# A change to a kernel

A Trainium2 kernel in raw Bass. Each change is traced through the code before it is run; then its result is given, and at the end why.

## The inputs

The reference program's inputs, by name, type and shape:

~~~text
x: float32 [16, 128, 128]
ctx_1024: float32 [16, 128, 128]
L0_xattn_Wq: float32 [16, 128, 64]
L0_xattn_Wk: float32 [16, 128, 64]
L0_xattn_Wv: float32 [16, 128, 64]
L0_xattn_Wo: float32 [1024, 128]
L0_ffn_w_gate: float32 [352, 128]
L0_ffn_w_up: float32 [352, 128]
L0_ffn_w_down: float32 [128, 352]
L1_xattn_Wq: float32 [128, 1024]
L1_xattn_Wk: float32 [128, 1024]
L1_xattn_Wv: float32 [128, 1024]
L1_xattn_Wk_ip: float32 [128, 1024]
L1_xattn_Wv_ip: float32 [128, 1024]
L1_xattn_Wo: float32 [1024, 128]
L1_xattn_bo: float32 [128]
L1_ffn_rw1: float32 [128, 512]
L1_ffn_rb1: float32 [512]
L1_ffn_rw2: float32 [512, 8]
L1_ffn_rb2: float32 [8]
L1_ffn_w1: float32 [8, 128, 512]
L1_ffn_b1: float32 [8, 512]
L1_ffn_w2: float32 [8, 512, 128]
L1_ffn_b2: float32 [8, 128]
~~~

## The kernel

This version passes the check below. Parts that the changes do not touch are left out, as marked.

~~~python
from contextlib import ExitStack
import concourse.bass as bass
from concourse import mybir
ALU = mybir.AluOpType
ACT = mybir.ActivationFunctionType
AX_X = mybir.AxisListType.X
F32 = mybir.dt.float32
F32R = mybir.dt.float32r
I32 = mybir.dt.int32
U32 = mybir.dt.uint32
P = 128
B, S, D = 16, 128, 128
H, HD = 16, 64
INNER = H * HD
PAIR = 2
GROUPS = B // PAIR
HB = 4
BLOCKS = H // HB
STEPS = BLOCKS * 2
# ... lines 20 to 24 left out
E, HID, TOPK = 8, 512, 2
KT_HID = HID // P
QUAD = 4
QUADS = B // QUAD
# ... lines 29 to 32 left out
FFN_REST = (2 * PAIR * FF + 2 * 3 * PAIR * FF // QB + 4 * PAIR * D + 4 * FF + len(FT) * D
            + PAIR * FF + PAIR * len(FT) * S + 2 * 8) - E * KT_HID * D
L1_W = {"Wq": 0, "Wk": 1024, "Wv": 2048, "Wk_ip": 3072, "Wv_ip": 4096}
L1_COLS = 5 * 1024
MOE_COLS = HID + E * HID
def build_program(nc, x, ctx_in, L0_Wq, L0_Wk, L0_Wv, L0_Wo, w_gate, w_up, w_down,
                  L1_Wq, L1_Wk, L1_Wv, L1_Wk_ip, L1_Wv_ip, L1_Wo, L1_bo,
                  rw1, rb1, rw2, rb2, w1, b1, w2, b2, out):
    keep = ExitStack()
    def sem(name):
        return keep.enter_context(nc.semaphore(name))
    def sbuf(name, shape, dt=F32, mem=None):
        return (mem or keep).enter_context(nc.sbuf_tensor(name, shape, dt))
    def psum_banks(names, mem):
        return [mem.enter_context(nc.psum_tensor(n, [P, 512], F32)) for n in names]
    with keep:
        x_sb = sbuf("x_sb", [P, B, D])
        ctxT_hi = sbuf("ctxT_hi", [P, GROUPS, S, PAIR], F32R)
        ctxT_lo = sbuf("ctxT_lo", [P, GROUPS, S, PAIR], F32R)
        xnT_hi = sbuf("xnT_hi", [P, B, S], F32R)
        xnT_lo = sbuf("xnT_lo", [P, B, S], F32R)
        ident = sbuf("ident", [P, P])
        minus_half = sbuf("minus_half", [P, B])
# ... lines 56 to 59 left out
        fsq = sbuf("fsq", [P, PAIR, D])
        fz = sbuf("fz", [P, PAIR, D])
        ones_row = sbuf("ones_row", [1, P])
        iota_e = sbuf("iota_e", [P, E])
        mem = ExitStack()
        Wo = [sbuf("Wo0", [P, INNER // P, D], F32, mem), None]
        l0_hi = sbuf("l0_hi", [P, 3, INNER], F32R, mem)
        l0_lo = sbuf("l0_lo", [P, 3, INNER], F32R, mem)
        causal = sbuf("causal", [P, S], F32, mem)
        mem.close()
        moe_hi = sbuf("moe_hi", [P, MOE_COLS], F32R)
        moe_lo = sbuf("moe_lo", [P, MOE_COLS], F32R)
# ... lines 72 to 79 stand in the diff
        rb2_bc = sbuf("rb2_bc", [P, E])
        b2_sb = sbuf("b2_sb", [E, D])
        mem = ExitStack()
        NQ = PAIR * FF
        q_xn = sbuf("q_xn", [P, NQ], F32, mem)
        q_c = sbuf("q_c", [P, NQ], F32, mem)
        q_scale = [sbuf(f"q_scale{i}", [P, 3, NQ // QB], F32, mem) for i in range(2)]
        fx = sbuf("fx", [P, PAIR, D], F32, mem)
        fy = sbuf("fy", [P, PAIR, D], F32, mem)
# ... lines 89 to 92 left out
        dnT = sbuf("dnT", [P, len(FT), D], F32, mem)
        over = ExitStack()
        fw_raw = sbuf("fw_raw", [P, 2, len(FT), P], F32, over)
        dw_raw = sbuf("dw_raw", [P, FF], F32, over)
        over.close()
        silu_h = sbuf("silu_h", [P, PAIR, FF], F32, mem)
        hqT = sbuf("hqT", [P, PAIR, len(FT), S], F32, mem)
# ... lines 100 to 105 stand in the diff
        stats = sbuf("stats", [P, B, 6], F32, mem)
        mean_var = sbuf("mean_var", [P, B, 2], F32, mem)
        w_raw = [sbuf(f"w_raw{i}", [P, INNER], F32, mem) for i in range(3)]
        ctx_sb = sbuf("ctx_sb", [P, B, D], F32, mem)
        xn_sb = [sbuf(f"xn_sb{i}", [P, QUAD, D], F32, mem) for i in range(2)]
        mem.close()
        mem = ExitStack()
# ... lines 113 to 116 left out
        probs = [sbuf(f"probs{i}", [P, HB, S], F32, mem) for i in range(2)]
        probsT = [sbuf(f"probsT{i}", [P, HB, S], F32, mem) for i in range(4)]
        headsT = sbuf("headsT", [P, PAIR, TILES, S], F32, mem)
        st_hi = [sbuf(f"st_hi{i}", [P, PAIR, S], F32R, mem) for i in range(2)]
        st_lo = [sbuf(f"st_lo{i}", [P, PAIR, S], F32R, mem) for i in range(2)]
        neg_max = sbuf("neg_max", [P, 4, 2, HB], F32, mem)
        sums = sbuf("sums", [P, 4, 2, HB], F32, mem)
# ... lines 124 to 130 stand in the diff
        idx_f = sbuf("idx_f", [P, B, TOPK], F32, mem)
# ... lines 132 to 139 stand in the diff
        mem.close()
        mem = ExitStack()
        ps_scores = psum_banks(["ps_s0", "ps_s1"], mem)
        ps_proj = psum_banks(["ps_j0", "ps_j1"], mem)
        ps_pT, ps_heads = psum_banks(["ps_t", "ps_h"], mem)
        pf = psum_banks(["pf0", "pf1"], mem)
        mem.close()
        mem = ExitStack()
# ... lines 148 to 153 stand in the diff
        s_w0 = [sem(f"w0_loaded{i}") for i in range(3)]
        s_big1 = sem("l1_raw_loaded")
        s_small = sem("small_loaded")
        s_const = sem("constants")
        s_split0_hi = sem("l0_hi_ready")
        s_split0_lo = sem("l0_lo_ready")
        s_ctxp = sem("ctx_transposed")
        s_ctx_hi = sem("ctx_hi_ready")
        s_ctx_lo = sem("ctx_lo_ready")
        s_split1 = sem("l1_split")
        s_fz = sem("ffn_pad_zeroed")
        s_fw = sem("ffn_w_loaded")
        s_bigm = sem("moe_raw_loaded")
# ... lines 167 to 172 stand in the diff
            def rebase(self, n):
                self.n = n
            def mark(self, ins):
                ins.then_inc(self.sem, 1)
                self.n = self.n + 1
            def need(self):
                self.eng.wait_ge(self.sem, self.n)
            def link(self, ins):
                ins.then_inc(self.sem, 1)
                self.n = self.n + 1
                self.eng.wait_ge(self.sem, self.n)
        def wait_pos(eng, s, n):
            if not isinstance(n, int) or n > 0:
                eng.wait_ge(s, n)
        def norm_sems(l):
            return {k: sem(f"norm{l}_{k}") for k in ("stats", "rstd", "xn", "xnT", "hi", "lo")}
        NS = {0: norm_sems(0)}
        norm_chain = [sem("norm0_chain")]
        def norm_stats(dve, l):
            chain_sem = norm_chain[l]
            for b in range(B):
                ins = nc.vector.bn_stats(stats[:, b, :], x_sb[:, b, :])
            ins.then_inc(chain_sem, 1)
            dve.wait_ge(chain_sem, 1)
            for b in range(B):
# ... lines 198 to 200 left out
            nc.vector.tensor_scalar(rstd[:, :], mean_var[:, :, 1], EPS, None, ALU.add).then_inc(NS[l]["stats"], 1)
        def norm_low(dve, l):
            with dve.Fori(0, QUADS // 2) as r:
                for j in range(2):
                    q = 2 * r + j
                    dve.wait_ge(NS[l]["hi"], q + 1)
                    nc.vector.tensor_tensor(xnT_lo[:, bass.ds(q * QUAD, QUAD), :],
                                            pn[j][:, :].rearrange("p (b s) -> p b s", b=QUAD),
                                            xnT_hi[:, bass.ds(q * QUAD, QUAD), :].bitcast(F32),
                                            ALU.subtract).then_inc(NS[l]["lo"], 1)
        def norm_gpsimd(pool, l):
# ... lines 212 to 214 left out
            nc.gpsimd.tensor_tensor(shift[:, :], mean_var[:, :, 0], rstd[:, :], ALU.mult).then_inc(NS[l]["rstd"], 1)
            pool.wait_ge(NS[l]["rstd"], 2)
            nc.gpsimd.tensor_scalar(shift[:, :], shift[:, :], -1.0, None, ALU.mult).then_inc(NS[l]["rstd"], 1)
        def norm_scalar(act, l):
            act.wait_ge(NS[l]["rstd"], 3)
            with act.Fori(0, QUADS // 2) as r:
                for j in range(2):
                    q = 2 * r + j
                    for b in range(QUAD):
                        ins = nc.scalar.activation(xn_sb[j][:, b, :], x_sb[:, bass.ds(q * QUAD + b, 1), :],
                                                   ACT.Identity, bias=shift[:, bass.ds(q * QUAD + b, 1)],
                                                   scale=rstd[:, bass.ds(q * QUAD + b, 1)])
                    ins.then_inc(NS[l]["xn"], 1)
                for j in range(2):
                    q = 2 * r + j
                    act.wait_ge(NS[l]["xnT"], q + 1)
                    nc.scalar.activation(xnT_hi[:, bass.ds(q * QUAD, QUAD), :],
                                         pn[j][:, :].rearrange("p (b s) -> p b s", b=QUAD),
                                         ACT.Copy).then_inc(NS[l]["hi"], 1)
        def norm_tensor(pe, l):
            def quad(q, j):
                pe.wait_ge(NS[l]["xn"], q + 1)
                wait_pos(pe, NS[l]["lo"], q - 1)
                for b in range(QUAD):
                    ins = nc.tensor.transpose(pn[j][:, b * S:(b + 1) * S], xn_sb[j][:, b, :], ident[:, :])
                ins.then_inc(NS[l]["xnT"], 1)
            for j in range(2):
                quad(j, j)
            with pe.Fori(1, QUADS // 2) as r:
                for j in range(2):
                    quad(2 * r + j, j)
        SS = {k: sem(k) for k in
              ("scores_ready", "masked", "shifted", "exp_ready", "sums_ready", "probs_ready", "pT_ready",
               "pT_copied", "heads_ready", "heads_copied", "out_ready", "x_updated", "q_ready", "k_ready",
               "v_ready", "q_copied", "k_copied", "v_copied", "ctx_staged", "max_ready", "sum_ready",
# ... lines 250 to 252 left out
        NG = 2 * GROUPS
# ... lines 254 to 287 left out
        def three_pass(pe, psum, w, w_cols, act_hi, act_lo, start=True, stop=True):
            hi, lo = w
            nc.tensor.matmul(psum, lo[:, w_cols], act_hi, start=start, stop=False)
            nc.tensor.matmul(psum, hi[:, w_cols], act_lo, start=False, stop=False)
            return nc.tensor.matmul(psum, hi[:, w_cols], act_hi, start=False, stop=stop)
        def trunk_tensor(pe):
            def project_q(m, g, hb, lay):
                wait_pos(pe, SS["k_copied"], m)
                bank = ps_proj[(3 * hb + 1) % 2]
# ... lines 297 to 301 left out
            def project_k(m, g, hb, lay):
                wait_pos(pe, SS["v_copied"], m - 1)
                bank = ps_proj[(3 * hb) % 2]
# ... lines 305 to 310 left out
            def project_v(m, G, hb, lay, last):
# ... lines 312 to 314 left out
                bank = ps_proj[(3 * hb) % 2]
# ... lines 316 to 324 left out
                ins.then_inc(SS["v_ready"], 1)
# ... lines 326 to 394 left out
            def step(G, g, s, lay, prev, first=False, last=False, nxt=None, f=None):
# ... lines 396 to 452 left out
                if s % 2 == 1 and (s >= 5 or not first) and s < STEPS + 4:
# ... lines 454 to 467 left out
                    ins.then_inc(SS["out_ready"], 1)
# ... lines 469 to 472 left out
        def trunk_scalar(act):
# ... lines 474 to 478 left out
            def copy_k(m, hb):
                act.wait_ge(SS["k_ready"], m + 1)
                nc.scalar.activation(KT[hb % 2][:, :, :, :],
                                     ps_proj[(3 * hb) % 2][:, :].rearrange("p (t s b) -> p t b s", t=TILES, b=PAIR),
                                     ACT.Copy).then_inc(SS["k_copied"], 1)
            def weights_slot(s):
                if s in (3, 5):
                    i = s // 2 - 1
                    act.wait_ge(SS["wT_ready"], i + 1)
                    nc.scalar.activation(guT_hi[:, i, :], pf[i][:, 0:FF], ACT.Copy).then_inc(SS["w_hi"], 1)
# ... lines 489 to 500 left out
            def high(g, bank, name):
                act.wait_ge(SS["t" + name], g + 1)
                nc.scalar.activation(xnT_hi[:, bass.ds(g * PAIR, PAIR), :],
                                     bank[:, 0:PAIR * S].rearrange("p (b s) -> p b s", b=PAIR),
                                     ACT.Copy).then_inc(SS["hi" + name], 1)
# ... lines 506 to 514 left out
            def slot(s, n, a, c, d):
                if s == 0 and a is not None:
                    act.wait_ge(SS["tA"], a + 1)
                    wait_pos(act, SS["up"], a)
                    nc.scalar.activation(fqT_hi[:, :, :].rearrange("p b s -> p (b s)"), pf[0][:, 0:PAIR * S],
                                         ACT.Copy).then_inc(SS["hiA"], 1)
                if s == 2 and c is not None:
                    for b in range(PAIR):
# ... lines 523 to 527 left out
                        nc.scalar.activation(hqT[0:FT[2][1], b, 2, :], pf[b][0:FT[2][1], 2 * S:3 * S],
                                             ACT.Copy).then_inc(SS["hT_copied"], 1)
# ... lines 530 to 537 left out
            def step(G, g, s, lay, prev, first=False, last=False, nxt=None, f=None):
# ... lines 539 to 545 left out
                if s < STEPS:
                    if par == 0 and (hb + 1 < BLOCKS or not last):
                        copy_k(m + 1, (hb + 1) % BLOCKS)
                    if par == 1:
                        act.wait_ge(SS["v_ready"], m + 1)
                        wait_pos(act, SS["heads_ready"], m - 1)
                        nc.scalar.activation(V[hb % 2][:, :, :].rearrange("p b d -> p (b d)"),
                                             ps_proj[(3 * hb) % 2][:, :], ACT.Copy).then_inc(SS["v_copied"], 1)
# ... lines 554 to 559 left out
                if (s >= 2 or not first) and s - 2 < STEPS:
                    act.wait_ge(SS["pT_ready"], n - 1)
                    wait_pos(act, SS["heads_ready"], G * BLOCKS + (s - 6) // 2 + 1)
                    nc.scalar.activation(probsT[(s - 2) % 4][:, :, :].rearrange("p h s -> p (h s)"),
                                         ps_pT[:, :], ACT.Copy).then_inc(SS["pT_copied"], 1)
                if s % 2 == 0 and (s >= 4 or not first) and s < STEPS + 4:
                    mr = G * BLOCKS + (s - 4) // 2
                    act.wait_ge(SS["heads_ready"], mr + 1)
                    wait_pos(act, SS["out_ready"], mr)
                    nc.scalar.activation(headsT[:, :, :, :].rearrange("p b t s -> p (b t s)"),
                                         ps_heads[:, :], ACT.Copy).then_inc(SS["heads_copied"], 1)
# ... lines 571 to 576 left out
        def trunk_vector(dve):
            chain, count = Chain(dve, "t_chain"), {}
            def update_x(mr, g):
                dve.wait_ge(SS["out_ready"], mr + 1)
                wait_pos(dve, SS["x_updated"], mr)
                xs = x_sb[:, bass.ds(g * PAIR, PAIR), :]
                nc.vector.tensor_tensor(xs, ps_heads[:, 0:PAIR * D].rearrange("p (b d) -> p b d", b=PAIR), xs,
                                        ALU.add).then_inc(SS["x_updated"], 1)
# ... lines 585 to 622 left out
            def weights_slot(s, part):
# ... lines 624 to 647 left out
                if (s, part) in ((4, 2), (6, 2)):
                    i = s // 2 - 2
                    dve.wait_ge(SS["w_hi"], i + 1)
                    nc.vector.tensor_tensor(guT_lo[:, i, :], pf[i][:, 0:FF], guT_hi[:, i, :].bitcast(F32),
                                            ALU.subtract).then_inc(SS["w_lo"], 1)
            def row_sums(which, xs):
                chain.mark(nc.vector.tensor_reduce(fmean[:, which, :], xs, AX_X, ALU.add))
            def center(which, dst, xs, name):
                chain.need()
                nc.vector.scalar_tensor_tensor(out=dst[:, :, :], in0=bc_d(fmean[:, which, :]), scalar=-1.0 / D,
                                               in1=xs, op0=ALU.mult, op1=ALU.add).then_inc(SS["center" + name], 1)
# ... lines 659 to 661 left out
            def low(g, bank, name):
                dve.wait_ge(SS["hi" + name], g + 1)
                nc.vector.tensor_tensor(xnT_lo[:, bass.ds(g * PAIR, PAIR), :],
                                        bank[:, 0:PAIR * S].rearrange("p (b s) -> p b s", b=PAIR),
                                        xnT_hi[:, bass.ds(g * PAIR, PAIR), :].bitcast(F32),
                                        ALU.subtract).then_inc(SS["lo" + name], 1)
# ... lines 668 to 673 left out
            def slot(s, part, n, a, c, d):
# ... lines 675 to 712 left out
                if a is not None and at == (0, 3):
                    dve.wait_ge(SS["hiA"], a + 1)
                    nc.vector.tensor_tensor(fqT_lo[:, :, :],
                                            pf[0][:, 0:PAIR * S].rearrange("p (b s) -> p b s", b=PAIR),
                                            fqT_hi[:, :, :].bitcast(F32), ALU.subtract).then_inc(SS["loA"], 1)
                if c is not None:
                    if at == (3, 2):
                        dve.wait_ge(SS["down"], c + 1)
                        nc.vector.tensor_tensor(x_of(c), pf[1][:, 0:PAIR * D].rearrange("p (b d) -> p b d", b=PAIR),
                                                x_of(c), ALU.add).then_inc(SS["x_ffn"], 1)
# ... lines 723 to 731 left out
                if d is not None:
                    if at == (4, 3):
                        dve.wait_ge(SS["x_updated"], (GROUPS + d + 1) * BLOCKS)
# ... lines 735 to 738 left out
                    if at == (6, 3):
                        scale_rows(d, 2, fz, "D").then_inc(SS["xnD"], 1)
# ... lines 741 to 764 left out
            def step(G, g, s, lay, prev, first=False, last=False, nxt=None, f=None):
# ... lines 766 to 783 left out
                if s < STEPS:
# ... lines 785 to 788 left out
                    if lay == 0:
                        nc.vector.tensor_tensor(sc[:, :, :], src,
                                                causal[:, :].rearrange("p (a s) -> p a s", a=1).broadcast_to([P, HB, S]),
                                                ALU.add).then_inc(SS["masked"], 1)
# ... lines 793 to 806 left out
                if s < STEPS:
                    dve.wait_ge(SS["max_ready"], n + 1)
                    for i, (k0, k1) in enumerate(SEGS[lay]):
                        ins = nc.vector.tensor_tensor(sc[:, :, k0:k1], src[:, :, k0:k1],
                                                      over_keys(neg_max[:, s % 4, i, :], k1 - k0), ALU.add)
                    ins.then_inc(SS["shifted"], 1)
                if (s >= 1 or not first) and s - 1 < STEPS:
                    dve.wait_ge(SS["sum_ready"], n)
                    nc.vector.reciprocal(rsums[:, p4, 0:len(SEGS[before]), :],
# ... lines 816 to 822 left out
        def trunk_gpsimd(pool):
            def stage(G, g, lay):
                for i, (k0, k1) in enumerate(SEGS[lay]):
                    for st, src in ((st_hi, ctxT_hi), (st_lo, ctxT_lo)):
                        ins = nc.gpsimd.tensor_copy(st[i][:, :, k0:k1],
                                                    src[:, bass.ds(g, 1), k0:k1, :].rearrange("p g s b -> p (g b) s"))
                ins.then_inc(SS["ctx_staged"], 1)
            def rstd_of(g, which, name):
                pool.wait_ge(SS["ms" + name], g + 1)
                nc.gpsimd.tensor_tensor(frstd[:, which, :], fms[:, which, :], eps_sb[:, :],
                                        ALU.add).then_inc(SS["rstd" + name], 1)
# ... lines 834 to 836 left out
            def slot(s, n, a, c, d):
# ... lines 838 to 841 left out
                if s == 6 and d is not None:
                    rstd_of(d, 2, "D")
            def step(G, g, s, lay, prev, first=False, last=False, nxt=None, f=None):
# ... lines 845 to 847 left out
                if (s >= 1 or not first) and s - 1 < STEPS:
# ... lines 849 to 851 left out
                    for i, (k0, k1) in enumerate(SEGS[prev if s == 0 else lay]):
                        ins = nc.gpsimd.tensor_tensor(probs[(s - 1) % 2][:, :, k0:k1], scores[r][:, :, k0:k1],
                                                      rsums[:, r, i, :].rearrange("p (h a) -> p h a", a=1)
                                                      .broadcast_to([P, HB, k1 - k0]), ALU.mult)
                    ins.then_inc(SS["probs_ready"], 1)
                if lay == 0:
                    hi, lo, loaded, n_loads, split, per = l1_hi, l1_lo, s_big1, 5, s_split1, L1_COLS // GROUPS
                else:
                    hi, lo, loaded, n_loads, split, per = moe_hi, moe_lo, s_bigm, 2, s_splitm, MOE_COLS // GROUPS
                s_copy, s_low = ((1, 3), (5, 6))[lay]
                if s == s_copy:
                    if isinstance(g, int) and g == 0:
                        pool.wait_ge(loaded, 16 * n_loads)
                        if lay == 1:
                            pool.wait_ge(SS["x_updated"], GROUPS * BLOCKS)
                    cols = bass.ds(g * per, per)
                    nc.gpsimd.tensor_copy(hi[:, cols], big_raw[:, cols]).then_inc(split, 1)
                if s == s_low:
                    cols = bass.ds(g * per, per)
                    pool.wait_ge(split, 2 * g + 1)
                    nc.gpsimd.tensor_tensor(lo[:, cols], big_raw[:, cols], hi[:, cols].bitcast(F32),
                                            ALU.subtract).then_inc(split, 1)
                if s == STEPS - 1 and not last:
                    pool.wait_ge(SS["v_ready"], (G + 1) * BLOCKS)
                    if nxt != lay:
                        for st in (st_hi, st_lo):
                            nc.gpsimd.memset(st[0][:, :, TEXT:S].bitcast(F32), 0.0)
                            nc.gpsimd.memset(st[1][:, :, 0:TEXT].bitcast(F32), 0.0)
                    stage(G + 1, 0 if nxt != lay else g + 1, nxt)
            stage(0, 0, 0)
# ... lines 882 to 889 stand in the diff
        def moe_tensor(pe, slot):
            pe.wait_ge(s_splitm, 2 * GROUPS)
            nb = E * KT_HID + KT_HID
            nc.tensor.transpose(pm_b[:, 0:nb], bias_rows[:, :], ident[0:nb, 0:nb]).then_inc(MS["bias"], 1)
            def router_tile(q, k):
                wait_pos(pe, MS["r_silu"], q * KT_HID + k - 1)
                three_pass(pe, pm_h[k % 2][:, :], (moe_hi, moe_lo), slice(k * P, (k + 1) * P),
                           xnT_hi[:, bass.ds(q * QUAD, QUAD), :],
                           xnT_lo[:, bass.ds(q * QUAD, QUAD), :]).then_inc(MS["rh"], 1)
            def router_logits(q, k):
                pe.wait_ge(MS["r_silu"], q * KT_HID + k + 1)
                if k == 0:
                    wait_pos(pe, MS["lg_copied"], q)
                for b in range(QUAD):
                    ins = nc.tensor.matmul(pm_l[:, b * E:(b + 1) * E], hidT[k][:, b, :], rw2_sb[:, k, :],
                                           start=(k == 0 and b == 0), stop=(k == KT_HID - 1), skip_group_check=True)
                ins.then_inc(MS["lg"], 1)
            for k in range(KT_HID):
                router_tile(0, k)
            slot(7, None, None, None, GROUPS - 1)
            pe.wait_ge(SS["x_updated"], NG * BLOCKS)
            for k in range(KT_HID):
                router_tile(1, k)
                router_logits(0, k)
            pe.wait_ge(SS["loD"], GROUPS)
            with pe.Fori(2, QUADS) as q:
                for k in range(KT_HID):
                    router_tile(q, k)
# ... lines 918 to 957 stand in the diff
            act.wait_ge(MS["bias"], 1)
            nc.scalar.activation(biasT[:, :], pm_b[:, 0:nb], ACT.Copy).then_inc(MS["bias_copied"], 1)
            act.wait_ge(MS["bias_copied"], 1)
            def router(q):
                for k in range(KT_HID):
                    act.wait_ge(MS["rh"], q * KT_HID + k + 1)
                    wait_pos(act, MS["lg"], (q - 1) * KT_HID + k + 1)
                    nc.scalar.activation(hidT[k][:, :, :].rearrange("p b s -> p (b s)"), pm_h[k % 2][:, :], ACT.Silu,
                                         bias=biasT[:, E * KT_HID + k:E * KT_HID + k + 1]).then_inc(MS["r_silu"], 1)
            router(0)
            slot(7, None, None, None, GROUPS - 1)
            with act.Fori(1, QUADS) as q:
                router(q)
            act.wait_ge(MS["lg"], QUADS * KT_HID)
            def experts(q, first=False):
                for e in range(E):
# ... lines 974 to 995 stand in the diff
                nc.vector.tensor_tensor(lq, pm_l[:, 0:QUAD * E].rearrange("p (b e) -> p b e", b=QUAD),
                                        rb2_bc[:, :].rearrange("p (a e) -> p a e", a=1).broadcast_to([P, QUAD, E]),
                                        ALU.add).then_inc(MS["lg_copied"], 1)
            dve.wait_ge(MS["lg_copied"], QUADS)
            for b in range(B):
                ins = nc.vector.max(top_val[:, b, :], logits[:, b, :])
            ins.then_inc(MS["top"], 1)
# ... lines 1003 to 1052 stand in the diff
            for q in range(QUADS):
                for b in range(QUAD):
                    ins = nc.tensor.transpose(pn[2 + q][:, b * S:(b + 1) * S], ctx_sb[:, q * QUAD + b, :], ident[:, :])
                ins.then_inc(s_ctxp, 1)
        def ctx_view(t, q):
            return t[:, q * 2:q * 2 + 2, :, :].rearrange("p g s b -> p g b s")
        def ctx_psum(q):
            return pn[2 + q][:, :].rearrange("p (g b s) -> p g b s", g=QUAD // PAIR, b=PAIR)
        def setup_scalar(act):
            for i in range(3):
                act.wait_ge(s_w0[i], 16)
                nc.scalar.activation(l0_hi[:, i, :], w_raw[i][:, :], ACT.Copy).then_inc(s_split0_hi, 1)
            for q in range(QUADS):
                act.wait_ge(s_ctxp, q + 1)
                nc.scalar.activation(ctx_view(ctxT_hi, q), ctx_psum(q), ACT.Copy).then_inc(s_ctx_hi, 1)
        def setup_vector(dve):
            for i in range(3):
                dve.wait_ge(s_split0_hi, i + 1)
                nc.vector.tensor_tensor(l0_lo[:, i, :], w_raw[i][:, :], l0_hi[:, i, :].bitcast(F32),
                                        ALU.subtract).then_inc(s_split0_lo, 1)
            for q in range(QUADS):
                dve.wait_ge(s_ctx_hi, q + 1)
# ... lines 1075 to 1080 stand in the diff
            sp.dma_start(ctx_sb[:, :, :], ctx_in.rearrange("b s d -> s b d")).then_inc(s_ctx, 16)
            for i, w in enumerate((L0_Wq, L0_Wk, L0_Wv)):
                sp.dma_start(w_raw[i][:, :].rearrange("d (h e) -> d h e", h=H),
                             w.rearrange("h d e -> d h e")).then_inc(s_w0[i], 16)
            sp.dma_start(Wo[0][:, :, :], L0_Wo.rearrange("(t p) n -> p t n", p=P)).then_inc(s_small, 16)
            sp.wait_ge(s_fz, 1)
            for i, w in enumerate((w_gate, w_up)):
                sp.dma_start(fw_raw[:, i, 0:2, :], w[0:2 * P, :].rearrange("(t p) n -> p t n", p=P)).then_inc(s_fw, 16)
                sp.dma_start(fw_raw[0:FT[2][1], i, 2, :], w[2 * P:FF, :]).then_inc(s_fw, 16)
            sp.dma_start(dw_raw[:, :], w_down).then_inc(s_fw, 16)
            for name, w in (("Wq", L1_Wq), ("Wk", L1_Wk), ("Wv", L1_Wv), ("Wk_ip", L1_Wk_ip), ("Wv_ip", L1_Wv_ip)):
                sp.dma_start(big_raw[:, L1_W[name]:L1_W[name] + INNER], w).then_inc(s_big1, 16)
            sp.dma_start(Wo[1][:, :, :], L1_Wo.rearrange("(t p) n -> p t n", p=P)).then_inc(s_small, 16)
            sp.dma_start(bias_rows[0:E * KT_HID, :], b1.rearrange("e (k p) -> (e k) p", p=P)).then_inc(s_small, 16)
            sp.dma_start(bias_rows[E * KT_HID:, :], rb1.rearrange("(k p) -> k p", p=P)).then_inc(s_small, 16)
            for bb in range(PAIR):
                sp.dma_start(bo2[:, bb, :], L1_bo.rearrange("(a n) -> a n", a=1)).then_inc(s_small, 16)
            sp.dma_start(rw2_sb[:, :, :], rw2.rearrange("(k p) e -> p k e", p=P)).then_inc(s_small, 16)
            sp.dma_start(rb2_bc[:, :], rb2.rearrange("(a e) -> a e", a=1).broadcast_to([P, E])).then_inc(s_small, 16)
            sp.dma_start(b2_sb[:, :], b2).then_inc(s_small, 16)
            sp.wait_ge(s_split1, 2 * GROUPS)
            sp.dma_start(big_raw[:, 0:HID], rw1).then_inc(s_bigm, 16)
            sp.dma_start(big_raw[:, HID:MOE_COLS].rearrange("d (e n) -> d e n", e=E),
# ... lines 1104 to 1114 stand in the diff
            nc.gpsimd.memset(ident[:, :], 0.0).then_inc(s_const, 1)
            nc.gpsimd.memset(fw_raw[:, :, 2, :], 0.0).then_inc(s_fz, 1)
            nc.gpsimd.memset(causal[:, :], 0.0)
            nc.gpsimd.memset(minus_half[:, :], -0.5)
            nc.gpsimd.memset(eps_sb[:, :], EPS)
            nc.gpsimd.memset(ones_row[:, :], 1.0)
            pool.wait_ge(s_const, 1)
            nc.gpsimd.affine_select(out=ident[:, :], in_=ident[:, :], compare_op=ALU.not_equal, fill=1.0,
                                    base=0, pattern=[[-1, P]], channel_multiplier=1).then_inc(s_const, 1)
            pool.wait_ge(s_const, 2)
            nc.gpsimd.iota(iota_e[:, :], pattern=[[1, E]], base=0, channel_multiplier=0,
# ... lines 1126 to 1129 left out
            pool.wait_ge(s_ctx_lo, QUADS)
            pool.wait_ge(NS[0]["lo"], QUADS)
            trunk_gpsimd(pool)
        @block.scalar
        def _(act):
# ... lines 1135 to 1137 left out
            act.wait_ge(NS[0]["lo"], QUADS)
            moe_scalar(act, trunk_scalar(act))
        @block.tensor
        def _(pe):
            setup_tensor(pe)
            norm_tensor(pe, 0)
            pe.wait_ge(NS[0]["lo"], QUADS)
            pe.wait_ge(s_ctx_lo, QUADS)
# ... lines 1146 to 1149 left out
        def _(dve):
# ... lines 1151 to 1155 left out
            dve.wait_ge(NS[0]["lo"], QUADS)
# ... lines 1157 to 1163 left out
_OUT = (B, S, D)
def kernel(**inputs):
# ... lines 1166 to 1171 left out
    for name in _INS:
        a = _np.ascontiguousarray(inputs[name])
        arrays[f"in_{name}_dram"] = a
        args.append(nc.dram_tensor(f"in_{name}_dram", a.shape, _mybir.dt.from_np(a.dtype), kind="ExternalInput").ap())
    args.append(nc.dram_tensor("out_dram", _OUT, _mybir.dt.float32, kind="ExternalOutput").ap())
# ... lines 1177 to 1179 left out
~~~

## The check

Each version is built for the chip and then run in the instruction-level simulator with its race detector on. The run must end, and the outputs must be finite and agree with the reference within bounds. A version can fail by a data race, a semaphore race, a deadlock, NaN or inf, wrong values, a read of memory that it has not written, or a refusal by the build. The simulator fills memory that was never written with NaN and refuses most reads of bytes that still belong to an earlier tile.

## Change 1, to the kernel above

~~~diff
--- before.py
+++ after.py
@@ -72,8 +72,13 @@
         Wo[1] = sbuf("Wo1", [P, INNER // P, D])
         bo2 = sbuf("bo2", [1, PAIR, D])
         big_raw = sbuf("big_raw", [P, L1_COLS])
-        l1_hi = sbuf("l1_hi", [P, L1_COLS], F32R)
-        l1_lo = sbuf("l1_lo", [P, L1_COLS], F32R)
+        mem = ExitStack()
+        l1_hi = sbuf("l1_hi", [P, L1_COLS], F32R, mem)
+        l1_lo = sbuf("l1_lo", [P, L1_COLS], F32R, mem)
+        mem.close()
+        w2_hi = sbuf("w2_hi", [P, E, KT_HID, D], F32R)
+        w2_lo = sbuf("w2_lo", [P, E, KT_HID, D], F32R)
+        hidT = [sbuf(f"hidT{i}", [P, QUAD, S]) for i in range(KT_HID)]
         bias_rows = sbuf("bias_rows", [E * KT_HID + KT_HID, P])
         biasT = sbuf("biasT", [P, E * KT_HID + KT_HID])
         rw2_sb = sbuf("rw2_sb", [P, KT_HID, E])
@@ -100,6 +105,8 @@
         mem.close()
         w2_sb = sbuf("w2_sb", [P, E, KT_HID, D], F32)
         ffn_rest = sbuf("ffn_rest", [P, FFN_REST])
+        gatesT = big_raw[0:E, 0:B * S].rearrange("e (b s) -> e b s", b=B)
+        gates_dram = nc.dram_tensor("gates_scratch", (E, B, S), F32, kind="Internal").ap()
         mem = ExitStack()
         shift = sbuf("shift", [P, B], F32, mem)
         rstd = sbuf("rstd", [P, B], F32, mem)
@@ -124,7 +131,12 @@
         rsums = sbuf("rsums", [P, 4, 2, HB], F32, mem)
         mem.close()
         mem = ExitStack()
-        hidT = [sbuf(f"hidT{i}", [P, QUAD, S], F32, mem) for i in range(KT_HID)]
+        hid_hi = [sbuf(f"hid_hi{i}", [P, QUAD, S], F32R, mem) for i in range(KT_HID)]
+        hid_lo = [sbuf(f"hid_lo{i}", [P, QUAD, S], F32R, mem) for i in range(KT_HID)]
+        gate_bc = sbuf("gate_bc", [P, E, QUAD, S], F32, mem)
+        gated = big_raw[:, B * S:B * S + QUAD * S]
+        gatesT_q = big_raw[0:E, B * S + QUAD * S:B * S + 2 * QUAD * S]
+        accT = sbuf("accT", [P, QUAD, S], F32, mem)
         logits = sbuf("logits", [P, B, E], F32, mem)
         top_val = sbuf("top_val", [P, B, E], F32, mem)
         top_idx = sbuf("top_idx", [P, B, E], U32, mem)
@@ -132,8 +144,6 @@
         gate_p = sbuf("gate_p", [P, 4, B], F32, mem)
         pick = sbuf("pick", [P, TOPK, B, E], F32, mem)
         gates = sbuf("gates", [P, B, E], F32, mem)
-        gstat = sbuf("gstat", [P, QUAD, E], F32, mem)
-        gatesT = sbuf("gatesT", [E, QUAD, S], F32, mem)
         mem.close()
         mem = ExitStack()
         pn = psum_banks([f"pn{i}" for i in range(8)], mem)
@@ -148,6 +158,7 @@
         pm_h = psum_banks(["pm_h0", "pm_h1"], mem)
         pm_y = psum_banks(["pm_y0", "pm_y1"], mem)
         pm_b, pm_l = psum_banks(["pm_b", "pm_l"], mem)
+        pm_y += psum_banks(["pm_y2", "pm_y3"], mem)
         mem.close()
         s_x = sem("x_loaded")
         s_ctx = sem("ctx_loaded")
@@ -167,6 +178,7 @@
         s_w2 = sem("w2_loaded")
         s_splitm = sem("moe_split")
         s_out = sem("out_stored")
+        s_bc = [sem(f"gates_of_expert_loaded{e}") for e in range(E)]
         class Chain:
             def __init__(self, eng, name):
                 self.eng, self.sem, self.n = eng, sem(name), 0
@@ -882,8 +894,9 @@
             trunk(pool, step)
             slot(6, None, None, None, GROUPS - 1)
         MS = {k: sem(f"m_{k}") for k in
-              ("rh", "r_silu", "lg", "lg_copied", "top", "exp", "gates", "gT", "gT_copied", "b2y", "x_b2",
-               "eh", "e_silu", "y", "y_added", "bias", "bias_copied", "dif", "gstat")}
+              ("rh", "r_silu", "lg", "lg_copied", "top", "exp", "gates", "gT", "gT_copied", "gT_quad", "gT_stored",
+               "w2_hi", "w2_lo", "eh", "e_silu", "e_hi", "e_lo", "y", "y_gated", "y_summed", "out_ready", "x_final",
+               "bias", "bias_copied", "dif")}
         RH = slice(0, HID)
         def expert_cols(e, k):
             return slice(HID + e * HID + k * P, HID + e * HID + (k + 1) * P)
@@ -918,40 +931,53 @@
                     router_logits(q - 1, k)
             for k in range(KT_HID):
                 router_logits(QUADS - 1, k)
-            pe.wait_ge(s_w2, 16)
-            def experts(q):
-                xh, xl = xnT_hi[:, bass.ds(q * QUAD, QUAD), :], xnT_lo[:, bass.ds(q * QUAD, QUAD), :]
-                def second(e, k):
-                    pe.wait_ge(MS["e_silu"], (q * E + e) * KT_HID + k + 1)
-                    if k == 0:
-                        wait_pos(pe, MS["y_added"], q * E + e - 1)
-                    for b in range(QUAD):
-                        ins = nc.tensor.matmul(pm_y[e % 2][:, b * D:(b + 1) * D], hidT[k][:, b, :],
-                                               w2_sb[:, e, k, :], start=(k == 0 and b == 0),
-                                               stop=(k == KT_HID - 1), skip_group_check=True)
-                    ins.then_inc(MS["y"], 1)
-                for i in range(E * KT_HID + 1):
-                    if i < E * KT_HID:
-                        e, k = i // KT_HID, i % KT_HID
-                        wait_pos(pe, MS["e_silu"], (q * E + e) * KT_HID + k - 1)
-                        three_pass(pe, pm_h[k % 2][:, :], (moe_hi, moe_lo), expert_cols(e, k),
-                                   xh, xl).then_inc(MS["eh"], 1)
-                    if i > 0:
-                        second((i - 1) // KT_HID, (i - 1) % KT_HID)
-                pe.wait_ge(MS["gstat"], q + 1)
+            pe.wait_ge(MS["w2_lo"], 1)
+            def first(q, e, k):
+                wait_pos(pe, MS["e_silu"], (q * E + e) * KT_HID + k - 1)
+                three_pass(pe, pm_h[k % 2][:, :], (moe_hi, moe_lo), expert_cols(e, k),
+                           xnT_hi[:, bass.ds(q * QUAD, QUAD), :],
+                           xnT_lo[:, bass.ds(q * QUAD, QUAD), :]).then_inc(MS["eh"], 1)
+            def second(q, e, k):
+                pe.wait_ge(MS["e_lo"], (q * E + e) * KT_HID + k + 1)
+                if k == 0:
+                    wait_pos(pe, MS["y_gated"], q * E + e - 3)
+                hh, hl = (t[k][:, :, :].rearrange("p b s -> p (b s)") for t in (hid_hi, hid_lo))
+                bank = pm_y[e % 4][:, :]
+                nc.tensor.matmul(bank, w2_lo[:, e, k, :], hh, start=(k == 0), stop=False)
+                nc.tensor.matmul(bank, w2_hi[:, e, k, :], hl, start=False, stop=False)
+                nc.tensor.matmul(bank, w2_hi[:, e, k, :], hh, start=False,
+                                 stop=(k == KT_HID - 1)).then_inc(MS["y"], 1)
+            def finish(q):
+                pe.wait_ge(MS["y_summed"], (q + 1) * (E - 1))
+                pe.wait_ge(MS["gT_quad"], q + 1)
+                wait_pos(pe, MS["x_final"], q)
+                for b in range(QUAD):
+                    nc.tensor.matmul(pm_l[:, b * D:(b + 1) * D], accT[:, b, :], ident[:, :], start=True, stop=False)
+                    ins = nc.tensor.matmul(pm_l[:, b * D:(b + 1) * D], gatesT_q[:, b * S:(b + 1) * S], b2_sb[:, :],
+                                           start=False, stop=True)
+                ins.then_inc(MS["out_ready"], 1)
+            def gates_transpose(q):
+                pe.wait_ge(MS["gates"], 1)
                 wait_pos(pe, MS["gT_copied"], q)
                 for b in range(QUAD):
-                    ins = nc.tensor.transpose(pm_b[0:E, b * S:(b + 1) * S], gstat[:, b, :], ident[:, :])
+                    ins = nc.tensor.transpose(pm_b[0:E, b * S:(b + 1) * S], gates[:, q * QUAD + b, :], ident[:, :])
                 ins.then_inc(MS["gT"], 1)
-                wait_pos(pe, MS["x_b2"], q)
-                pe.wait_ge(MS["gT_copied"], q + 1)
-                for b in range(QUAD):
-                    ins = nc.tensor.matmul(pm_l[:, b * D:(b + 1) * D], gatesT[:, b, :], b2_sb[:, :],
-                                           start=True, stop=True)
-                ins.then_inc(MS["b2y"], 1)
-            experts(0)
+            TILES_E = E * KT_HID
+            LAG = 2
+            def experts(q, is_first=False):
+                for i in range(TILES_E + LAG):
+                    if i < TILES_E:
+                        first(q, i // KT_HID, i % KT_HID)
+                    if i >= LAG:
+                        second(q, (i - LAG) // KT_HID, (i - LAG) % KT_HID)
+                    if is_first and i in (8, 10, 12, 14):
+                        gates_transpose((i - 8) // 2)
+                    if not is_first and i == LAG:
+                        finish(q - 1)
+            experts(0, True)
             with pe.Fori(1, QUADS) as q:
                 experts(q)
+            finish(QUADS - 1)
         def moe_scalar(act, slot):
             nc.scalar.preload_act_table(ACT.Silu)
             nb = E * KT_HID + KT_HID
@@ -974,22 +1000,27 @@
                     for k in range(KT_HID):
                         i = (q * E + e) * KT_HID + k
                         act.wait_ge(MS["eh"], i + 1)
-                        wait_pos(act, MS["y"], i - KT_HID + 1)
+                        wait_pos(act, MS["e_lo"], i - KT_HID + 1)
                         nc.scalar.activation(hidT[k][:, :, :].rearrange("p b s -> p (b s)"), pm_h[k % 2][:, :],
                                              ACT.Silu, bias=biasT[:, e * KT_HID + k:e * KT_HID + k + 1])\
                             .then_inc(MS["e_silu"], 1)
+                        act.wait_ge(MS["e_silu"], i + 1)
+                        wait_pos(act, MS["y"], i - KT_HID + 1)
+                        nc.scalar.activation(hid_hi[k][:, :, :], hidT[k][:, :, :], ACT.Copy).then_inc(MS["e_hi"], 1)
                     if first and e == 0:
                         act.wait_ge(MS["dif"], 1)
                         nc.scalar.activation(gate_p[:, 1, :], gate_p[:, 0, :], ACT.Exp).then_inc(MS["exp"], 1)
                         nc.scalar.preload_act_table(ACT.Silu)
-                act.wait_ge(MS["gT"], q + 1)
-                wait_pos(act, MS["b2y"], q)
-                nc.scalar.activation(gatesT[:, :, :].rearrange("e b s -> e (b s)"), pm_b[0:E, :],
-                                     ACT.Copy).then_inc(MS["gT_copied"], 1)
             experts(0, True)
             with act.Fori(1, QUADS) as q:
                 experts(q)
         def moe_vector(dve):
+            dve.wait_ge(s_w2, 16)
+            dve.wait_ge(SS["v_ready"], NG * BLOCKS)
+            nc.vector.tensor_copy(w2_hi[:, :, :, :], w2_sb[:, :, :, :]).then_inc(MS["w2_hi"], 1)
+            dve.wait_ge(MS["w2_hi"], 1)
+            nc.vector.tensor_tensor(w2_lo[:, :, :, :], w2_sb[:, :, :, :], w2_hi[:, :, :, :].bitcast(F32),
+                                    ALU.subtract).then_inc(MS["w2_lo"], 1)
             with dve.Fori(0, QUADS) as q:
                 dve.wait_ge(MS["lg"], (q + 1) * KT_HID)
                 lq = logits[:, bass.ds(q * QUAD, QUAD), :]
@@ -1003,50 +1034,91 @@
             dve.wait_ge(MS["top"], 1)
             nc.vector.tensor_tensor(gate_p[:, 0, :], top_val[:, :, 1], top_val[:, :, 0],
                                     ALU.subtract).then_inc(MS["dif"], 1)
-            for b in range(B):
-                ins = nc.vector.max_index(top_idx[:, b, :], top_val[:, b, :], logits[:, b, :])
-            ins.then_inc(MS["top"], 1)
-            dve.wait_ge(MS["top"], 2)
-            nc.vector.tensor_copy(idx_f[:, :, :], top_idx[:, :, 0:TOPK]).then_inc(MS["top"], 1)
-            dve.wait_ge(MS["exp"], 1)
             chain = Chain(dve, "m_chain")
-            chain.link(nc.vector.tensor_scalar(gate_p[:, 0, :], gate_p[:, 1, :], 1.0, None, ALU.add))
-            chain.link(nc.vector.reciprocal(gate_p[:, 2, :], gate_p[:, 0, :]))
-            chain.link(nc.vector.tensor_tensor(gate_p[:, 3, :], gate_p[:, 1, :], gate_p[:, 2, :], ALU.mult))
-            dve.wait_ge(MS["top"], 3)
-            def over_e(v):
-                return v.rearrange("p (b a) -> p b a", a=1).broadcast_to([P, B, E])
-            for c in range(TOPK):
-                chain.link(nc.vector.tensor_tensor(
-                    pick[:, c, :, :], over_e(idx_f[:, :, c]),
-                    iota_e[:, :].rearrange("p (a e) -> p a e", a=1).broadcast_to([P, B, E]), ALU.is_equal))
-                chain.link(nc.vector.tensor_tensor(pick[:, c, :, :], pick[:, c, :, :], over_e(gate_p[:, 2 + c, :]),
-                                                   ALU.mult))
-            nc.vector.tensor_tensor(gates[:, :, :], pick[:, 0, :, :], pick[:, 1, :, :],
-                                    ALU.add).then_inc(MS["gates"], 1)
-            dve.wait_ge(MS["gates"], 1)
-            def experts(q):
-                wait_pos(dve, MS["gT"], q)
-                wait_pos(dve, MS["y_added"], q * E)
-                nc.vector.tensor_copy(gstat[:, :, :], gates[:, bass.ds(q * QUAD, QUAD), :]).then_inc(MS["gstat"], 1)
-                dve.wait_ge(MS["gstat"], q + 1)
-                for e in range(E):
-                    dve.wait_ge(MS["y"], (q * E + e + 1) * KT_HID)
-                    wait_pos(dve, MS["y_added"], q * E + e)
-                    for b in range(QUAD):
-                        xb = x_sb[:, bass.ds(q * QUAD + b, 1), :].rearrange("p a d -> p (a d)")
-                        ins = nc.vector.scalar_tensor_tensor(out=xb, in0=pm_y[e % 2][:, b * D:(b + 1) * D],
-                                                             scalar=gstat[:, b, e:e + 1], in1=xb,
-                                                             op0=ALU.mult, op1=ALU.add)
-                    ins.then_inc(MS["y_added"], 1)
-                dve.wait_ge(MS["b2y"], q + 1)
-                dve.wait_ge(MS["y_added"], (q + 1) * E)
+            def gate_indices():
+                for b in range(B):
+                    ins = nc.vector.max_index(top_idx[:, b, :], top_val[:, b, :], logits[:, b, :])
+                ins.then_inc(MS["top"], 1)
+                dve.wait_ge(MS["top"], 2)
+                nc.vector.tensor_copy(idx_f[:, :, :], top_idx[:, :, 0:TOPK]).then_inc(MS["top"], 1)
+            def gate_values():
+                dve.wait_ge(MS["exp"], 1)
+                chain.link(nc.vector.tensor_scalar(gate_p[:, 0, :], gate_p[:, 1, :], 1.0, None, ALU.add))
+                chain.link(nc.vector.reciprocal(gate_p[:, 2, :], gate_p[:, 0, :]))
+                chain.link(nc.vector.tensor_tensor(gate_p[:, 3, :], gate_p[:, 1, :], gate_p[:, 2, :], ALU.mult))
+                dve.wait_ge(MS["top"], 3)
+                def over_e(v):
+                    return v.rearrange("p (b a) -> p b a", a=1).broadcast_to([P, B, E])
+                for c in range(TOPK):
+                    chain.link(nc.vector.tensor_tensor(
+                        pick[:, c, :, :], over_e(idx_f[:, :, c]),
+                        iota_e[:, :].rearrange("p (a e) -> p a e", a=1).broadcast_to([P, B, E]), ALU.is_equal))
+                    chain.link(nc.vector.tensor_tensor(pick[:, c, :, :], pick[:, c, :, :], over_e(gate_p[:, 2 + c, :]),
+                                                       ALU.mult))
+                nc.vector.tensor_tensor(gates[:, :, :], pick[:, 0, :, :], pick[:, 1, :, :],
+                                        ALU.add).then_inc(MS["gates"], 1)
+            def gates_copy(q):
+                dve.wait_ge(MS["gT"], q + 1)
+                nc.vector.tensor_copy(gatesT[:, q * QUAD:(q + 1) * QUAD, :].rearrange("e b s -> e (b s)"),
+                                      pm_b[0:E, :]).then_inc(MS["gT_copied"], 1)
+            def low(q, e, k):
+                i = (q * E + e) * KT_HID + k
+                dve.wait_ge(MS["e_hi"], i + 1)
+                wait_pos(dve, MS["y"], i - KT_HID + 1)
+                nc.vector.tensor_tensor(hid_lo[k][:, :, :], hidT[k][:, :, :], hid_hi[k][:, :, :].bitcast(F32),
+                                        ALU.subtract).then_inc(MS["e_lo"], 1)
+            def gate_sum(q, e):
+                n = q * E + e
+                dve.wait_ge(MS["y"], (n + 1) * KT_HID)
+                dve.wait_ge(s_bc[e], (q + 1) * 16)
+                if e > 1:
+                    wait_pos(dve, MS["y_summed"], q * (E - 1) + e - 1)
+                elif e == 1:
+                    wait_pos(dve, MS["y_summed"], q * (E - 1))
+                    dve.wait_ge(MS["y_gated"], n)
+                acc = accT[:, :, :].rearrange("p b s -> p (b s)")
+                g = gate_bc[:, e, :, :].rearrange("p b s -> p (b s)")
+                if e == 0:
+                    wait_pos(dve, MS["out_ready"], q)
+                    ins = nc.vector.tensor_tensor(acc, pm_y[e % 4][:, :], g, ALU.mult)
+                    ins.then_inc(MS["y_gated"], 1)
+                else:
+                    nc.vector.tensor_tensor(gated[:, :], pm_y[e % 4][:, :], g, ALU.mult).then_inc(MS["y_gated"], 1)
+                    dve.wait_ge(MS["y_gated"], n + 1)
+                    nc.vector.tensor_tensor(acc, acc, gated[:, :], ALU.add).then_inc(MS["y_summed"], 1)
+            def quad_gates(q):
+                wait_pos(dve, MS["out_ready"], q)
+                nc.vector.tensor_copy(gatesT_q, gatesT[:, bass.ds(q * QUAD, QUAD), :]
+                                      .rearrange("e b s -> e (b s)")).then_inc(MS["gT_quad"], 1)
+            def finish(q):
+                dve.wait_ge(MS["out_ready"], q + 1)
                 xq = x_sb[:, bass.ds(q * QUAD, QUAD), :]
                 nc.vector.tensor_tensor(xq, pm_l[:, :].rearrange("p (b d) -> p b d", b=QUAD), xq,
-                                        ALU.add).then_inc(MS["x_b2"], 1)
-            experts(0)
+                                        ALU.add).then_inc(MS["x_final"], 1)
+            GATE_LAG = 3
+            FIRST = {0: 15, 1: 16, 2: 17, 3: 19}
+            def experts(q, first=False):
+                if not first:
+                    quad_gates(q - 1)
+                for i in range(E * KT_HID + GATE_LAG):
+                    if i < E * KT_HID:
+                        low(q, i // KT_HID, i % KT_HID)
+                    if first and i == 1:
+                        gate_indices()
+                    if first and i == 5:
+                        gate_values()
+                    if first and i in (10, 12, 14, 16):
+                        gates_copy((i - 10) // 2)
+                    if not first and i == GATE_LAG + 1:
+                        finish(q - 1)
+                    for e in range(E):
+                        if i == (FIRST[e] if first and e in FIRST else (e + 1) * KT_HID - 1 + GATE_LAG):
+                            gate_sum(q, e)
+            experts(0, True)
             with dve.Fori(1, QUADS) as q:
                 experts(q)
+            quad_gates(QUADS - 1)
+            finish(QUADS - 1)
         def setup_tensor(pe):
             pe.wait_ge(s_const, 2)
             pe.wait_ge(s_ctx, 16)
@@ -1075,6 +1147,14 @@
                 nc.vector.tensor_tensor(ctx_view(ctxT_lo, q), ctx_psum(q), ctx_view(ctxT_hi, q).bitcast(F32),
                                         ALU.subtract).then_inc(s_ctx_lo, 1)
         block = keep.enter_context(nc.Block())
+        def load_gates(sp, q, e):
+            sp.dma_start(gate_bc[:, e:e + 1, :, :],
+                         gates_dram[e:e + 1, bass.ds(q * QUAD, QUAD), :].rearrange("(a e) b s -> a e b s", a=1)
+                         .broadcast_to([P, 1, QUAD, S])).then_inc(s_bc[e], 16)
+        def store(sp, q):
+            sp.wait_ge(MS["x_final"], q + 1)
+            sp.dma_start(out.rearrange("b s d -> s b d")[:, bass.ds(q * QUAD, QUAD), :],
+                         x_sb[:, bass.ds(q * QUAD, QUAD), :]).then_inc(s_out, 16)
         @block.sync
         def _(sp):
             sp.dma_start(x_sb[:, :, :], x.rearrange("b s d -> s b d")).then_inc(s_x, 16)
@@ -1104,11 +1184,21 @@
                          w1.rearrange("e d n -> d e n")).then_inc(s_bigm, 16)
             sp.wait_ge(SS["loC"], GROUPS)
             sp.dma_start(w2_sb[:, :, :, :], w2.rearrange("e (k p) n -> p e k n", p=P)).then_inc(s_w2, 16)
-            out_v = out.rearrange("b s d -> s b d")
             for q in range(QUADS):
-                sp.wait_ge(MS["x_b2"], q + 1)
-                sp.dma_start(out_v[:, q * QUAD:(q + 1) * QUAD, :],
-                             x_sb[:, q * QUAD:(q + 1) * QUAD, :]).then_inc(s_out, 16)
+                quad = slice(q * QUAD, (q + 1) * QUAD)
+                sp.wait_ge(MS["gT_copied"], q + 1)
+                sp.dma_start(gates_dram[:, quad, :], gatesT[:, quad, :]).then_inc(MS["gT_stored"], 16)
+                if q == 0:
+                    sp.wait_ge(MS["gT_stored"], 16)
+                    for e in range(E):
+                        load_gates(sp, 0, e)
+            sp.wait_ge(MS["gT_stored"], 16 * QUADS)
+            with sp.Fori(1, QUADS) as q:
+                for e in range(E):
+                    sp.wait_ge(MS["y_gated"], (q - 1) * E + e + 1)
+                    load_gates(sp, q, e)
+                store(sp, q - 1)
+            store(sp, QUADS - 1)
             sp.wait_ge(s_out, 16 * QUADS)
         @block.gpsimd
         def _(pool):
~~~

### Trace

1. The diff in order:
- `l1_hi`, `l1_lo` become closed scratch. `w2_hi`, `w2_lo` and four `hidT` are placed after the close.
- `gatesT`, `gated`, `gatesT_q` become views of `big_raw`, and `gates_scratch` is a DRAM tensor.
- The MoE scratch gains `hid_hi`, `hid_lo`, `gate_bc`, `accT` and loses `hidT`, `gstat`, `gatesT`.
- `pm_y` grows to four banks. New semaphores: `s_bc[e]` and several in `MS`.
- PE: `first`/`second` with LAG 2, three-pass `second`, `finish`, `gates_transpose`.
- ACT: an extra copy to `hid_hi`; the gate copy leaves.
- DVE: w2 split, deferred gate arithmetic, `low`, `gate_sum`, `quad_gates`, `finish`.
- SP: gates stores, broadcast loads, stores in a `Fori`.

2. Overlay bytes. `l1_hi`+`l1_lo` = 2 × 5120 × 4 = 40960. `w2_hi` and `w2_lo` are 16384 each and `hidT` is 4 × 2048 = 8192, together 40960, so they cover it exactly. MoE scratch: 8192 + 8192 + 16384 + 2048 + 512×3 + 128 + 256 + 1024 + 512 = 38272. The visible trunk scratch is 4096 + 8192 + 2048 + 4096 + 384 = 18816; the hidden lines 113-116 hold at least `KT`, `V`, scores and Q. KT and V in pairs of 2048 and four score tiles already make 16384, plus Q. The regions are thus comparable, but the full total cannot be formed.

3. Can w2's split overwrite live l1 weights? DVE waits `SS["v_ready"], NG * BLOCKS` = 64, the last V projection. Matmuls complete in program order, so earlier l1 reads are done. The exact issue lines are left out. `hidT` lies over `l1_lo` from column 3072; ACT writes it after `rh`, from matmuls issued after the trunk's. This closes through PE order.

4. `big_raw` views: columns 0-2047, 2048-2559, 2560-3071 were read by the Pool's split. `gates_copy` waits `gT`, and PE passed `pe.wait_ge(s_splitm, 2 * GROUPS)` before that. The other two views are written after `y` or later. Ordered.

5. New banks `pm_y2`, `pm_y3` are banks 6 and 7, the old `pf`. Their first write is `second(0,2,0)`, long after PE's `pe.wait_ge(SS["loD"], GROUPS)`. The last reader is finished.

6. Tile ring, i = tile number. `first` waits `e_silu` ≥ i−1, and the bank was used by i−2. ACT silu waits `e_lo` ≥ i−3, so tile i−4 has been read by both readers (`low` itself waited `e_hi`). The `hid_hi` copy waits `e_silu` ≥ i+1, then `y` ≥ i−3; `low` waits the same `y`. At i=0..3 of quad 0 nothing is waited for; ACT's earlier `MS["lg"], QUADS * KT_HID` covers the router's use of `hidT`. For i=35 (q=1, tile 3) the wait is 32, met by quad 0's last tile.

7. `pm_y[e % 4]`: second(n, k=0) waits `y_gated` ≥ n−3; n−4 is then gated. In quad 0, second(4,0) is at PE i=18 and needs y_gated 1, from DVE i=15, which needs `low(15)` and so PE i=15. second(5,0) at 22 needs DVE i=16, whose `low(16)` needs `y` ≥ 13, given at PE i=14. second(7,0) at 30 needs DVE i=19, whose gate_sum(3) needs `y` 16, given at PE i=17. No cycle.

8. Gates chain. ACT `exp` follows tiles 0-3 and `dif`, which DVE issues before `low(0)`. DVE i=5 makes `gates`; PE i=8 transposes quad 0; DVE i=10 copies. PE i=10 waits gT_copied 1 after `first(10)` is issued, and `low(10)` needs only `y` ≥ 7, given at PE i=8. The pairs 12 and 14 repeat it, and DVE i=16 takes the fourth. SP then stores, waits 16, and loads eight experts; DVE needs `s_bc[0]` at i=15. No dependency runs back.

9. Does `gT_stored` ≥ 16 have two possible causes? Only store 0 is issued before that wait, and the later wait takes the full 64. The Trainium skill's DMA page says only the full increments of all DMAs in flight mean landed data, and 64 is that total. `s_bc[e]` has one load in flight: load q waits `y_gated` ≥ (q−1)·8+e+1, which follows the DVE wait and the read of the old slice.

10. Accumulator. e=0 of quad q waits `out_ready` ≥ q, so PE has read `accT`. e=1 waits y_gated ≥ n and y_summed ≥ 7q; e=2 waits 7q+1; e=7 waits 7q+6. Both RAW on `acc` and WAR on `gated` are met. `gated` to the add: `y_gated` ≥ n+1. The order 15, 16, 17, 19, 22, ... 34 is increasing in e.

11. Quad turn, q=1. DVE sums expert 7 at i=34, then `quad_gates(0)`, then `low`. PE at i=2 does first(2), second(0), then `finish(0)`: y_summed ≥ 7, gT_quad ≥ 1, both given without PE. DVE i=4 does low(4), with `y` ≥ 33 from second(0), then finish waits `out_ready` 1. q=2: PE `finish(1)` waits `x_final` 1, set at DVE i=4 before. Last: `quad_gates(3)` waits out_ready 3, PE `finish(3)` waits 28, 4 and x_final 3. Balanced.

12. Does `quad_gates(q)` read DVE's own `gatesT` writes without a wait? Quad 0: DVE waited `s_bc` ≥ 16, which follows gT_copied 1 on SP. Quads 1-3: `s_bc` ≥ 32 follows `gT_stored` ≥ 64. Ordered, even under the rule that a DVE read-after-write needs a semaphore. `gatesT_q` reuse is guarded by `out_ready` ≥ q.

13. `pm_l` in `finish`: per b, start then accumulate, finished before the next b starts. The PSUM page of the Trainium skill says a start clears bits, not data, so earlier column groups survive. The shapes, K=128 then K=8, both fit output [128,128]. `gates_transpose` into `pm_b` follows ACT's waited `bias_copied` through `exp`.

14. `logits` now sits at offset 34816, over late trunk tiles. Its write follows `lg`, which PE signals after `x_updated` ≥ 64. Each DVE operation has at most one PSUM input. The F32R operands of PE are produced as F32R. The value is Σ gate·y transposed back plus gates·b2, the same formula as before.

15. Output: `store(q)` waits `x_final` ≥ q+1 and later `finish` touches other quads; the final wait is 64.

16. No fault was found. The riskiest access is the w2 split over l1 weights, closed by `dve.wait_ge(SS["v_ready"], NG * BLOCKS)`. What remains is the SBUF total and the hidden projection order. The forecast is a pass.

Verdict before the run: it passes the check (chance of passing: 83 in 100).

### Result

The version passed the check.

## Why change 1 passed

A near version failed with a semaphore race:

~~~text
SemaphoreRace: DVE (I-9169) waits for semaphore $194 m_bc_loaded >= 16, which can be met by SP (I-85) (incremented it to 16) and also by SP (I-92) (incremented it to 128): on hardware the wait may pass after either.
~~~

From that version to this one:

~~~diff
--- before.py
+++ after.py
@@ -179,4 +179,5 @@
         s_splitm = sem("moe_split")
         s_out = sem("out_stored")
+        s_bc = [sem(f"gates_of_expert_loaded{e}") for e in range(E)]
         class Chain:
             def __init__(self, eng, name):
@@ -894,5 +895,5 @@
             slot(6, None, None, None, GROUPS - 1)
         MS = {k: sem(f"m_{k}") for k in
-              ("rh", "r_silu", "lg", "lg_copied", "top", "exp", "gates", "gT", "gT_copied", "gT_quad", "gT_stored", "bc_loaded",
+              ("rh", "r_silu", "lg", "lg_copied", "top", "exp", "gates", "gT", "gT_copied", "gT_quad", "gT_stored",
                "w2_hi", "w2_lo", "eh", "e_silu", "e_hi", "e_lo", "y", "y_gated", "y_summed", "out_ready", "x_final",
                "bias", "bias_copied", "dif")}
@@ -1070,5 +1071,5 @@
                 n = q * E + e
                 dve.wait_ge(MS["y"], (n + 1) * KT_HID)
-                dve.wait_ge(MS["bc_loaded"], (n + 1) * 16)
+                dve.wait_ge(s_bc[e], (q + 1) * 16)
                 if e > 1:
                     wait_pos(dve, MS["y_summed"], q * (E - 1) + e - 1)
@@ -1150,5 +1151,5 @@
             sp.dma_start(gate_bc[:, e:e + 1, :, :],
                          gates_dram[e:e + 1, bass.ds(q * QUAD, QUAD), :].rearrange("(a e) b s -> a e b s", a=1)
-                         .broadcast_to([P, 1, QUAD, S])).then_inc(MS["bc_loaded"], 16)
+                         .broadcast_to([P, 1, QUAD, S])).then_inc(s_bc[e], 16)
         def store(sp, q):
             sp.wait_ge(MS["x_final"], q + 1)
~~~

The weakest place is the eight `gate_bc` loads that SP issues back to back in `for e in range(E)`, with no wait between them. `gate_sum` holds because it waits `dve.wait_ge(s_bc[e], (q + 1) * 16)`, and `load_gates` ends in `.then_inc(s_bc[e], 16)`. Each expert's counter has one load in flight. The load for quad q is issued only after `sp.wait_ge(MS["y_gated"], (q - 1) * E + e + 1)`, which follows DVE's wait and its read of the previous slice.

The near version used a single counter, with `dve.wait_ge(MS["bc_loaded"], (n + 1) * 16)`. Eight loads of 16 make 128. The message names DVE's wait for 16, met by SP I-85 (to 16) or by SP I-92 (to 128). These are likely the loads of experts 0 and 7.

The deciding rule fits the message: where a wait counts DMA increments, an increment that it does not count must be ordered after the wait or after the increments that the wait counts. The Trainium skill's DMA page supports it. Two DMAs in flight on one semaphore can fill the count before the first has fully landed, so each in-flight slot that is waited for in turn needs its own semaphore. On a chip the near version could therefore multiply by gates not yet loaded (not run).

The trace in hindsight. The forecast was right. Step 9 decided it: `s_bc[e]` "has one load in flight", with the reuse wait recounted as (q−1)·8+e+1. It did not contrast this with eight loads on one counter, and step 16 named the w2 split as riskiest instead.

Recounted and holding: 40960 and 38272 bytes, l1_lo column 3072, the waits at PE i=18, 22 and 30, and finish(3)'s 28, 4 and 3.

Step 3 rested on the unprinted projection order, step 2 could not form the SBUF total, and step 14's "late trunk tiles" was a guess about placement. The pass settles the build's space and, for the simulator only, those overlay orders.

To carry over. When several DMA loads are issued without waits between them and a consumer waits for each in turn, check that each in-flight slot has its own semaphore. Check also that its next load is issued only after the consumer has waited for and read the previous one.
